# Embedding lookups for the sixteen smallest tables moved from indirect DMA to one-hot matmuls, with operand placement, semaphores and loops reworked around them

A Trainium2 kernel in raw Bass, reviewed for correctness before it was run.

## The reference

~~~python
import numpy as np
import jax
import jax.numpy as jnp
def _softmax(x, axis=-1):
    return jax.nn.softmax(x, axis=axis)
def _gelu(x):
    return jax.nn.gelu(x, approximate=True)
def _silu(x):
    return jax.nn.silu(x)
def _sigmoid(x):
    return jax.nn.sigmoid(x)
def _layernorm(x, axis=-1, eps=1e-05):
    m = jnp.mean(x, axis=axis, keepdims=True)
    v = jnp.var(x, axis=axis, keepdims=True)
    return (x - m) / jnp.sqrt(v + eps)
def _scatter_add(tgt, idx, src, axis=0):
    return tgt.at[idx].add(src)
def _segment_sum(src, seg, n):
    return jax.ops.segment_sum(src, seg, n)
kernel_name = 'mk_dlrm_tower_d1_rec_r8_8823ed'
def setup_inputs(seed: int=0):
    np.random.seed(seed)
    _w = jnp.asarray
    def _rec_inputs():
        import jax
        import jax.numpy as jnp
        _tk = jax.random.key(seed)
        dense_ctx = jax.random.normal(jax.random.fold_in(_tk, 190), (2048, 16), jnp.float32)
        ids = jnp.stack([jax.random.randint(jax.random.fold_in(_tk, 200 + f), (2048,), 0, v, jnp.int32) for f, v in enumerate([12500, 1000, 1250, 1000, 1000, 12500, 1250, 125000, 125000, 12500, 12500, 1000, 1250, 125000, 1250, 125000, 1250, 125000, 1000, 1250, 1250, 1250, 1250, 1000, 1000, 1250, 12500, 125000, 12500, 125000, 125000, 125000])], axis=1)
        tbl_0 = 0.05 * jax.random.normal(jax.random.fold_in(_tk, 500 + 0), (12500, 16), jnp.float32)
        tbl_1 = 0.05 * jax.random.normal(jax.random.fold_in(_tk, 500 + 1), (1000, 16), jnp.float32)
        tbl_2 = 0.05 * jax.random.normal(jax.random.fold_in(_tk, 500 + 2), (1250, 16), jnp.float32)
        tbl_3 = 0.05 * jax.random.normal(jax.random.fold_in(_tk, 500 + 3), (1000, 16), jnp.float32)
        tbl_4 = 0.05 * jax.random.normal(jax.random.fold_in(_tk, 500 + 4), (1000, 16), jnp.float32)
        tbl_5 = 0.05 * jax.random.normal(jax.random.fold_in(_tk, 500 + 5), (12500, 16), jnp.float32)
        tbl_6 = 0.05 * jax.random.normal(jax.random.fold_in(_tk, 500 + 6), (1250, 16), jnp.float32)
        tbl_7 = 0.05 * jax.random.normal(jax.random.fold_in(_tk, 500 + 7), (125000, 16), jnp.float32)
        tbl_8 = 0.05 * jax.random.normal(jax.random.fold_in(_tk, 500 + 8), (125000, 16), jnp.float32)
        tbl_9 = 0.05 * jax.random.normal(jax.random.fold_in(_tk, 500 + 9), (12500, 16), jnp.float32)
        tbl_10 = 0.05 * jax.random.normal(jax.random.fold_in(_tk, 500 + 10), (12500, 16), jnp.float32)
        tbl_11 = 0.05 * jax.random.normal(jax.random.fold_in(_tk, 500 + 11), (1000, 16), jnp.float32)
        tbl_12 = 0.05 * jax.random.normal(jax.random.fold_in(_tk, 500 + 12), (1250, 16), jnp.float32)
        tbl_13 = 0.05 * jax.random.normal(jax.random.fold_in(_tk, 500 + 13), (125000, 16), jnp.float32)
        tbl_14 = 0.05 * jax.random.normal(jax.random.fold_in(_tk, 500 + 14), (1250, 16), jnp.float32)
        tbl_15 = 0.05 * jax.random.normal(jax.random.fold_in(_tk, 500 + 15), (125000, 16), jnp.float32)
        tbl_16 = 0.05 * jax.random.normal(jax.random.fold_in(_tk, 500 + 16), (1250, 16), jnp.float32)
        tbl_17 = 0.05 * jax.random.normal(jax.random.fold_in(_tk, 500 + 17), (125000, 16), jnp.float32)
        tbl_18 = 0.05 * jax.random.normal(jax.random.fold_in(_tk, 500 + 18), (1000, 16), jnp.float32)
        tbl_19 = 0.05 * jax.random.normal(jax.random.fold_in(_tk, 500 + 19), (1250, 16), jnp.float32)
        tbl_20 = 0.05 * jax.random.normal(jax.random.fold_in(_tk, 500 + 20), (1250, 16), jnp.float32)
        tbl_21 = 0.05 * jax.random.normal(jax.random.fold_in(_tk, 500 + 21), (1250, 16), jnp.float32)
        tbl_22 = 0.05 * jax.random.normal(jax.random.fold_in(_tk, 500 + 22), (1250, 16), jnp.float32)
        tbl_23 = 0.05 * jax.random.normal(jax.random.fold_in(_tk, 500 + 23), (1000, 16), jnp.float32)
        tbl_24 = 0.05 * jax.random.normal(jax.random.fold_in(_tk, 500 + 24), (1000, 16), jnp.float32)
        tbl_25 = 0.05 * jax.random.normal(jax.random.fold_in(_tk, 500 + 25), (1250, 16), jnp.float32)
        tbl_26 = 0.05 * jax.random.normal(jax.random.fold_in(_tk, 500 + 26), (12500, 16), jnp.float32)
        tbl_27 = 0.05 * jax.random.normal(jax.random.fold_in(_tk, 500 + 27), (125000, 16), jnp.float32)
        tbl_28 = 0.05 * jax.random.normal(jax.random.fold_in(_tk, 500 + 28), (12500, 16), jnp.float32)
        tbl_29 = 0.05 * jax.random.normal(jax.random.fold_in(_tk, 500 + 29), (125000, 16), jnp.float32)
        tbl_30 = 0.05 * jax.random.normal(jax.random.fold_in(_tk, 500 + 30), (125000, 16), jnp.float32)
        tbl_31 = 0.05 * jax.random.normal(jax.random.fold_in(_tk, 500 + 31), (125000, 16), jnp.float32)
        _rk = jax.random.fold_in(_tk, 7)
        W_top1 = 0.0441942 * jax.random.normal(jax.random.fold_in(_tk, 801), (512, 512), jnp.float32)
        W_top2 = 0.0441942 * jax.random.normal(jax.random.fold_in(_tk, 802), (512, 256), jnp.float32)
        W_top3 = 0.0625 * jax.random.normal(jax.random.fold_in(_tk, 803), (256, 1), jnp.float32)
        b_top1 = jnp.zeros((512,), jnp.float32)
        b_top2 = jnp.zeros((256,), jnp.float32)
        return (dense_ctx, ids, tbl_0, tbl_1, tbl_2, tbl_3, tbl_4, tbl_5, tbl_6, tbl_7, tbl_8, tbl_9, tbl_10, tbl_11, tbl_12, tbl_13, tbl_14, tbl_15, tbl_16, tbl_17, tbl_18, tbl_19, tbl_20, tbl_21, tbl_22, tbl_23, tbl_24, tbl_25, tbl_26, tbl_27, tbl_28, tbl_29, tbl_30, tbl_31, W_top1, b_top1, W_top2, b_top2, W_top3)
    dense_ctx, ids, tbl_0, tbl_1, tbl_2, tbl_3, tbl_4, tbl_5, tbl_6, tbl_7, tbl_8, tbl_9, tbl_10, tbl_11, tbl_12, tbl_13, tbl_14, tbl_15, tbl_16, tbl_17, tbl_18, tbl_19, tbl_20, tbl_21, tbl_22, tbl_23, tbl_24, tbl_25, tbl_26, tbl_27, tbl_28, tbl_29, tbl_30, tbl_31, W_top1, b_top1, W_top2, b_top2, W_top3 = _rec_inputs()
    def _L0_rec_setup():
        import jax, jax.numpy as jnp
        import numpy as np
        def _pair_indices(num_fields: int):
            row, col = ([], [])
            for i in range(num_fields - 1):
                for j in range(i + 1, num_fields):
                    row.append(i)
                    col.append(j)
            return (np.asarray(row, dtype=np.int32), np.asarray(col, dtype=np.int32))
        key = jax.random.key(seed)
        B, F, D = (2048, 32, 16)
        x = jax.random.normal(key, (B, F, D), dtype=jnp.float32)
        return {'x': x}
    _L0_rec_all = _L0_rec_setup()
    _L0_rec_in = {k: v for k, v in _L0_rec_all.items() if k in ()}
    del _L0_rec_all
    return {'dense_ctx': dense_ctx, 'ids': ids, 'tbl_0': tbl_0, 'tbl_1': tbl_1, 'tbl_2': tbl_2, 'tbl_3': tbl_3, 'tbl_4': tbl_4, 'tbl_5': tbl_5, 'tbl_6': tbl_6, 'tbl_7': tbl_7, 'tbl_8': tbl_8, 'tbl_9': tbl_9, 'tbl_10': tbl_10, 'tbl_11': tbl_11, 'tbl_12': tbl_12, 'tbl_13': tbl_13, 'tbl_14': tbl_14, 'tbl_15': tbl_15, 'tbl_16': tbl_16, 'tbl_17': tbl_17, 'tbl_18': tbl_18, 'tbl_19': tbl_19, 'tbl_20': tbl_20, 'tbl_21': tbl_21, 'tbl_22': tbl_22, 'tbl_23': tbl_23, 'tbl_24': tbl_24, 'tbl_25': tbl_25, 'tbl_26': tbl_26, 'tbl_27': tbl_27, 'tbl_28': tbl_28, 'tbl_29': tbl_29, 'tbl_30': tbl_30, 'tbl_31': tbl_31, 'W_top1': W_top1, 'b_top1': b_top1, 'W_top2': W_top2, 'b_top2': b_top2, 'W_top3': W_top3}
def reference(dense_ctx, ids, tbl_0, tbl_1, tbl_2, tbl_3, tbl_4, tbl_5, tbl_6, tbl_7, tbl_8, tbl_9, tbl_10, tbl_11, tbl_12, tbl_13, tbl_14, tbl_15, tbl_16, tbl_17, tbl_18, tbl_19, tbl_20, tbl_21, tbl_22, tbl_23, tbl_24, tbl_25, tbl_26, tbl_27, tbl_28, tbl_29, tbl_30, tbl_31, W_top1, b_top1, W_top2, b_top2, W_top3):
    import jax
    import jax.numpy as jnp
    def _L0_rec_ref(x):
        import jax, jax.numpy as jnp
        import numpy as np
        def _pair_indices(num_fields: int):
            row, col = ([], [])
            for i in range(num_fields - 1):
                for j in range(i + 1, num_fields):
                    row.append(i)
                    col.append(j)
            return (np.asarray(row, dtype=np.int32), np.asarray(col, dtype=np.int32))
        num_fields = x.shape[1]
        row, col = _pair_indices(num_fields)
        return jnp.sum(x[:, row, :] * x[:, col, :], axis=2)
    e = jnp.stack([tbl_0[ids[:, 0]], tbl_1[ids[:, 1]], tbl_2[ids[:, 2]], tbl_3[ids[:, 3]], tbl_4[ids[:, 4]], tbl_5[ids[:, 5]], tbl_6[ids[:, 6]], tbl_7[ids[:, 7]], tbl_8[ids[:, 8]], tbl_9[ids[:, 9]], tbl_10[ids[:, 10]], tbl_11[ids[:, 11]], tbl_12[ids[:, 12]], tbl_13[ids[:, 13]], tbl_14[ids[:, 14]], tbl_15[ids[:, 15]], tbl_16[ids[:, 16]], tbl_17[ids[:, 17]], tbl_18[ids[:, 18]], tbl_19[ids[:, 19]], tbl_20[ids[:, 20]], tbl_21[ids[:, 21]], tbl_22[ids[:, 22]], tbl_23[ids[:, 23]], tbl_24[ids[:, 24]], tbl_25[ids[:, 25]], tbl_26[ids[:, 26]], tbl_27[ids[:, 27]], tbl_28[ids[:, 28]], tbl_29[ids[:, 29]], tbl_30[ids[:, 30]], tbl_31[ids[:, 31]]], axis=1)
    z = _L0_rec_ref(e)
    z = z.reshape(z.shape[0], -1)
    h = jnp.concatenate([z, dense_ctx], axis=1)
    h = jnp.maximum(h @ W_top1 + b_top1, 0.0)
    h = jnp.maximum(h @ W_top2 + b_top2, 0.0)
    y = h @ W_top3
    return y
_drawn_inputs = setup_inputs
def setup_inputs(seed=0):
    import zlib
    import numpy as np
    out = dict(_drawn_inputs(seed))
    spreads = {'b_top1': (0.0, 0.1), 'b_top2': (0.0, 0.1)}
    factors = {'tbl_0': 5.13,
     'tbl_1': 4.794,
     'tbl_2': 4.543,
     'tbl_3': 4.594,
     'tbl_4': 3.864,
     'tbl_5': 4.949,
     'tbl_6': 4.526,
     'tbl_7': 4.033,
     'tbl_8': 4.548,
     'tbl_9': 4.489,
     'tbl_10': 4.592,
     'tbl_11': 4.315,
     'tbl_12': 4.014,
     'tbl_13': 4.257,
     'tbl_14': 4.562,
     'tbl_15': 4.513,
     'tbl_16': 4.159,
     'tbl_17': 4.793,
     'tbl_18': 4.109,
     'tbl_19': 4.501,
     'tbl_20': 4.148,
     'tbl_21': 4.351,
     'tbl_22': 4.544,
     'tbl_23': 4.689,
     'tbl_24': 4.824,
     'tbl_25': 4.17,
     'tbl_26': 4.571,
     'tbl_27': 4.422,
     'tbl_28': 4.644,
     'tbl_29': 4.452,
     'tbl_30': 4.512,
     'tbl_31': 5.047}
    for name, (base, spread) in spreads.items():
        noise = np.random.default_rng([zlib.crc32(name.encode()), seed]).standard_normal(out[name].shape)
        drawn = base * np.exp(spread * noise) if base else spread * noise
        out[name] = jnp.asarray(drawn.astype(out[name].dtype))
    for name, factor in factors.items():
        out[name] = (out[name] * factor).astype(out[name].dtype)
    return out
~~~

## The kernel before

This version passed the check below.

~~~python
from contextlib import ExitStack
import concourse.bass as bass
from concourse import mybir
P = 128
B, F, D = 2048, 32, 16
N_DENSE, H1, H2 = 16, 512, 256
N_PAIRS = F * (F - 1) // 2
TILES = B // P
SLOTS = 8
WRAP = F // 2
CHUNK = P // F
CHUNKS = (N_PAIRS + N_DENSE) // P
LAST = N_PAIRS - (CHUNKS - 1) * P
GROUP = 2
GROUPS = TILES // GROUP
GB = GROUP * P
F32 = mybir.dt.float32
I32 = mybir.dt.int32
ALU = mybir.AluOpType
ACT = mybir.ActivationFunctionType
AX = mybir.AxisListType
FIELDS = list(range(F))
def mlp_input_rows():
    rows = []
    for k in range(1, F // 2 + 1):
        for i in range(F if k < F // 2 else F // 2):
            a, b = sorted((FIELDS[i], FIELDS[(i + k) % F]))
            rows.append(a * (2 * F - a - 1) // 2 + b - a - 1)
    return rows + list(range(N_PAIRS, N_PAIRS + N_DENSE))
def dlrm_tower(nc, dense, ids, w1_rows, tables, w1, b1, w2, b2, w3, out):
    with ExitStack() as ctx:
        def sb(name, shape, dt=F32):
            return ctx.enter_context(nc.sbuf_tensor(name, shape, dt))
        def sem(name):
            return ctx.enter_context(nc.semaphore(name))
        emb = sb("emb", [P, SLOTS, (F + WRAP) * D])
        idx = sb("idx", [P, TILES, F], I32)
        prod = sb("prod", [P, CHUNKS, P * D])
        z_last = sb("z_last", [P, 2, P])
        zT = sb("zT", [P, 2, CHUNKS, GB])
        h1T = sb("h1T", [P, H1 // P, GB])
        h2T = sb("h2T", [P, H2 // P, GB])
        y = sb("y", [1, B])
        w1_sb = sb("w1_sb", [P, CHUNKS, H1])
        w2_sb = sb("w2_sb", [P, H1 // P, H2])
        w3_sb = sb("w3_sb", [P, H2 // P])
        b1_sb = sb("b1_sb", [P, H1 // P])
        b2_sb = sb("b2_sb", [P, H2 // P])
        rows_sb = sb("rows_sb", [P, CHUNKS], I32)
        ident = sb("ident", [P, P])
        bank = ctx.enter_context(nc.psum_tensor("bank", [P, 8, 512], F32))
        Z_BANK, H1_BANK, H2_BANK, Y_BANK = 0, 2, 4, 6
        ids_loaded = sem("ids_loaded")
        rows_loaded = sem("rows_loaded")
        w1_loaded = sem("w1_loaded")
        w_loaded = sem("w_loaded")
        dense_loaded = [sem(f"dense_loaded{i}") for i in range(2)]
        ident_zeroed = sem("ident_zeroed")
        ident_ready = sem("ident_ready")
        gathered = [sem(f"gathered{i}") for i in range(SLOTS)]
        wrapped = sem("wrapped")
        prod_ready = sem("prod_ready")
        turned = sem("turned")
        last_prod = sem("last_prod")
        z_last_ready = sem("z_last_ready")
        z_copied = sem("z_copied")
        h1_ready = sem("h1_ready")
        h1_done = sem("h1_done")
        h2_ready = sem("h2_ready")
        h2_done = sem("h2_done")
        y_ready = sem("y_ready")
        y_copied = sem("y_copied")
        stored = sem("stored")
        dense_v = dense.rearrange("(t p) m -> p t m", p=P)
        def tile_turned(t):
            return (CHUNKS - 1) * (t + 2)
        block = ctx.enter_context(nc.Block())
        @block.sync
        def _(sp):
            sp.dma_start(idx[:], ids.rearrange("(t p) f -> p t f", p=P)).then_inc(ids_loaded, 16)
            sp.dma_start(rows_sb[:], w1_rows).then_inc(rows_loaded, 16)
            for t in range(2):
                sp.dma_start(z_last[:, t, LAST:P], dense_v[:, t, :]).then_inc(dense_loaded[t], 16)
            sp.dma_start(w2_sb[:], w2.rearrange("(c p) n -> p c n", p=P)).then_inc(w_loaded, 16)
            sp.dma_start(w3_sb[:], w3).then_inc(w_loaded, 16)
            sp.dma_start(b1_sb[:], b1).then_inc(w_loaded, 16)
            sp.dma_start(b2_sb[:], b2).then_inc(w_loaded, 16)
            with sp.Fori(1, TILES // 2) as j:
                for s in range(2):
                    sp.wait_ge(turned, tile_turned(2 * j + s - 2))
                    sp.dma_start(z_last[:, s, LAST:P], dense_v[:, bass.ds(2 * j + s, 1), :]
                                 ).then_inc(dense_loaded[s], 16)
            sp.wait_ge(y_copied, GROUPS)
            sp.dma_start(out.rearrange("b o -> o b"), y[:]).then_inc(stored, 16)
            sp.wait_ge(stored, 16)
        @block.gpsimd
        def _(pool):
            nc.gpsimd.memset(ident[:], 0.0).then_inc(ident_zeroed, 1)
            pool.wait_ge(ident_zeroed, 1)
            nc.gpsimd.affine_select(out=ident[:], in_=ident[:], compare_op=ALU.not_equal, fill=1.0, base=0,
                                    pattern=[[-1, P]], channel_multiplier=1).then_inc(ident_ready, 1)
            pool.wait_ge(ids_loaded, 16)
            def gather(t, s):
                if t >= SLOTS:
                    pool.wait_ge(prod_ready, 3 * (t - SLOTS + 1))
                for pos, f in enumerate(FIELDS):
                    nc.gpsimd.indirect_dma_start(
                        emb[:, s, pos * D:(pos + 1) * D], None, tables[f],
                        bass.IndirectOffsetOnAxis(ap=idx[:, t, f:f + 1], axis=0)).then_inc(gathered[s], 16)
            for t in range(TILES):
                gather(t, t % SLOTS)
                if t == 0:
                    pool.wait_ge(rows_loaded, 16)
                    for c in range(CHUNKS):
                        nc.gpsimd.indirect_dma_start(
                            w1_sb[:, c, :], None, w1,
                            bass.IndirectOffsetOnAxis(ap=rows_sb[:, c:c + 1], axis=0)).then_inc(w1_loaded, 16)
        @block.vector
        def _(dve):
            nc.vector.memset(y[:, 1:2], 0.0).then_inc(turned, CHUNKS - 1)
            nc.vector.memset(y[:, 2:3], 0.0).then_inc(z_copied, 2)
            nc.vector.memset(y[:, 3:4], 0.0).then_inc(h1_done, 2)
            def products(s, c):
                k0 = 1 + c * CHUNK
                ks = CHUNK if c < CHUNKS - 1 else CHUNK - 1
                e = emb[:, s, 0:F * D].unsqueeze(1).to_broadcast([P, ks, F * D])
                e2 = windows(s, k0, ks)
                return nc.vector.tensor_tensor(
                    prod[:, c, 0:ks * F * D].rearrange("p (k x) -> p k x", k=ks), e, e2, ALU.mult)
            def windows(s, k0, ks):
                w = emb[:, s, k0 * D:k0 * D + F * D]
                w = w.unsqueeze(1).to_broadcast([P, ks, F * D])
                ap = [list(x) for x in w.ap]
                ap[1][0] = D
                return bass.AP(tensor=w.tensor, offset=w.offset, ap=ap)
            with dve.Fori(0, TILES // SLOTS) as half:
                for s in range(SLOTS):
                    t = half * SLOTS + s
                    dve.wait_ge(gathered[s], (half + 1) * 16 * F)
                    nc.vector.tensor_copy(emb[:, s, F * D:], emb[:, s, 0:WRAP * D]).then_inc(wrapped, 1)
                    dve.wait_ge(wrapped, t + 1)
                    products(s, CHUNKS - 1)
                    half_way = (CHUNK - 1) * F * D
                    nc.vector.tensor_tensor(prod[:, CHUNKS - 1, half_way:LAST * D], emb[:, s, 0:F * D // 2],
                                            emb[:, s, F * D // 2:F * D], ALU.mult).then_inc(last_prod, 1)
                    dve.wait_ge(turned, 3 * t + 1)
                    products(s, 0).then_inc(prod_ready, 1)
                    dve.wait_ge(last_prod, t + 1)
                    nc.vector.tensor_reduce(z_last[:, s % 2, 0:LAST],
                                            prod[:, CHUNKS - 1, 0:LAST * D].rearrange("p (a d) -> p a d", d=D),
                                            AX.X, ALU.add).then_inc(z_last_ready, 1)
                    dve.wait_ge(turned, 3 * t + 2)
                    products(s, 1).then_inc(prod_ready, 1)
                    dve.wait_ge(turned, 3 * t + 3)
                    products(s, 2).then_inc(prod_ready, 1)
        @block.tensor
        def _(pe):
            def sum_chunk(t, s, c):
                pe.wait_ge(prod_ready, 3 * t + c + 1)
                v = prod[:, c, :].rearrange("p (a d) -> p d a", d=D)
                for d in range(D):
                    mm = nc.tensor.matmul(bank[:, Z_BANK + s % 2, c * P:(c + 1) * P], v[:, d, :], ident[:],
                                          start=(d == 0), stop=(d == D - 1), is_transpose=True)
                mm.then_inc(turned, 1)
            def turn_last(t, s):
                pe.wait_ge(z_last_ready, t + 1)
                pe.wait_ge(dense_loaded[s % 2], (t - s % 2) * 8 + 16)
                c = CHUNKS - 1
                nc.tensor.matmul(bank[:, Z_BANK + s % 2, c * P:(c + 1) * P], z_last[:, s % 2, :], ident[:],
                                 start=True, stop=True, is_transpose=True)
            def layer1(g, half, n):
                pe.wait_ge(h1_done, 4 * g + n + 1)
                for c in range(CHUNKS):
                    mm = nc.tensor.matmul(bank[:, H1_BANK + n % 2, 0:GB], w1_sb[:, c, n * P:(n + 1) * P],
                                          zT[:, half, c, :], start=(c == 0), stop=(c == CHUNKS - 1))
                mm.then_inc(h1_ready, 1)
            def layer2(g, m):
                if m == 0:
                    pe.wait_ge(h1_done, 4 * g + 4 + 2)
                for c in range(H1 // P):
                    mm = nc.tensor.matmul(bank[:, H2_BANK + m, 0:GB], w2_sb[:, c, m * P:(m + 1) * P],
                                          h1T[:, c, :], start=(c == 0), stop=(c == H1 // P - 1))
                mm.then_inc(h2_ready, 1)
            def layer3(g):
                pe.wait_ge(h2_done, 2 * g + 2)
                for c in range(H2 // P):
                    mm = nc.tensor.matmul(bank[0:1, Y_BANK, 0:GB], w3_sb[:, c:c + 1],
                                          h2T[:, c, :], start=(c == 0), stop=(c == H2 // P - 1))
                mm.then_inc(y_ready, 1)
            def group(g, half, mlp):
                prev = 1 - half
                t = 2 * g
                pe.wait_ge(z_copied, t + 1)
                sum_chunk(t, 0, 0)
                if mlp:
                    pe.wait_ge(z_copied, t + 2)
                    layer1(g - 1, prev, 0)
                turn_last(t, 0)
                sum_chunk(t, 0, 1)
                if mlp:
                    layer1(g - 1, prev, 1)
                sum_chunk(t, 0, 2)
                if mlp:
                    layer1(g - 1, prev, 2)
                pe.wait_ge(z_copied, t + 2)
                sum_chunk(t + 1, 1, 0)
                if mlp:
                    layer1(g - 1, prev, 3)
                turn_last(t + 1, 1)
                sum_chunk(t + 1, 1, 1)
                if mlp:
                    layer2(g - 1, 0)
                    layer2(g - 1, 1)
                sum_chunk(t + 1, 1, 2)
                if mlp:
                    layer3(g - 1)
            pe.wait_ge(ident_ready, 1)
            group(0, 0, False)
            pe.wait_ge(w1_loaded, 16 * CHUNKS)
            pe.wait_ge(w_loaded, 64)
            with pe.Fori(0, GROUPS // 2 - 1) as j:
                group(2 * j + 1, 1, True)
                group(2 * j + 2, 0, True)
            group(GROUPS - 1, 1, True)
            pe.wait_ge(z_copied, TILES + 2)
            for n in range(4):
                layer1(GROUPS - 1, 1, n)
            for m in range(2):
                layer2(GROUPS - 1, m)
            layer3(GROUPS - 1)
        @block.scalar
        def _(act):
            def copy_z(t, half, s):
                act.wait_ge(turned, tile_turned(t))
                nc.scalar.copy(zT[:, half, :, s * P:(s + 1) * P],
                               bank[:, Z_BANK + s, :].rearrange("p (c b) -> p c b", c=CHUNKS)
                               ).then_inc(z_copied, 1)
            def relu1(g, n):
                act.wait_ge(h1_ready, 4 * g + n + 1)
                nc.scalar.activation(h1T[:, n, :], bank[:, H1_BANK + n % 2, 0:GB], ACT.Relu,
                                     bias=b1_sb[:, n:n + 1]).then_inc(h1_done, 1)
            def relu2(g, m):
                act.wait_ge(h2_ready, 2 * g + m + 1)
                nc.scalar.activation(h2T[:, m, :], bank[:, H2_BANK + m, 0:GB], ACT.Relu,
                                     bias=b2_sb[:, m:m + 1]).then_inc(h2_done, 1)
            def copy_y(g):
                act.wait_ge(y_ready, g + 1)
                nc.scalar.copy(y[0:1, bass.ts(g, GB)], bank[0:1, Y_BANK, 0:GB]).then_inc(y_copied, 1)
            def group(g, half):
                relu1(g - 1, 0)
                relu1(g - 1, 1)
                copy_z(2 * g, half, 0)
                relu1(g - 1, 2)
                relu1(g - 1, 3)
                relu2(g - 1, 0)
                relu2(g - 1, 1)
                copy_z(2 * g + 1, half, 1)
                copy_y(g - 1)
            act.wait_ge(w_loaded, 64)
            copy_z(0, 0, 0)
            copy_z(1, 0, 1)
            with act.Fori(0, GROUPS // 2 - 1) as j:
                group(2 * j + 1, 1)
                group(2 * j + 2, 0)
            group(GROUPS - 1, 1)
            for n in range(4):
                relu1(GROUPS - 1, n)
            for m in range(2):
                relu2(GROUPS - 1, m)
            copy_y(GROUPS - 1)
def kernel(**inputs):
    import numpy as np
    import concourse.bacc as bacc
    from concourse.bass_utils import run_bass_kernel_spmd
    nc = bacc.Bacc("TRN2", target_bir_lowering=False, num_devices=1)
    arrays = {}
    def given(name, a):
        a = np.ascontiguousarray(a)
        arrays[name] = a
        return nc.dram_tensor(name, a.shape, mybir.dt.from_np(a.dtype), kind="ExternalInput").ap()
    rows = np.array(mlp_input_rows(), np.int32).reshape(CHUNKS, P).T
    tables = [given(f"tbl_{f}", inputs[f"tbl_{f}"]) for f in range(F)]
    args = dict(dense=given("dense", inputs["dense_ctx"]), ids=given("ids", inputs["ids"]),
                w1_rows=given("w1_rows", rows), tables=tables)
    for short, name in (("w1", "W_top1"), ("w2", "W_top2")):
        args[short] = given(short, inputs[name])
    for short, name in (("b1", "b_top1"), ("b2", "b_top2"), ("w3", "W_top3")):
        args[short] = given(short, np.asarray(inputs[name]).reshape(-1, P).T)
    out = nc.dram_tensor("y_out", (B, 1), F32, kind="ExternalOutput").ap()
    dlrm_tower(nc, out=out, **args)
    r = run_bass_kernel_spmd(nc, [arrays], core_ids=[0])
    return r.results[0]["y_out"]
~~~

## The change

The sixteen smallest tables are held in SBUF as ten slices of up to 125 rows, and their rows are selected on TensorE by one-hot matrices instead of by per-row gathers. Each fp32 table is split into three bf16 parts, so the selection runs as bf16 matmuls and a second small matmul adds the parts back to fp32 while turning the batch onto the partitions. Table pairs are pipelined across ScalarE, VectorE and TensorE with double-buffered parts and ids and a ring of five one-hot slots. ScalarE then copies the finished rows into both places of `emb` that need them, which removes the old wrap copy and half of the gathers.

~~~diff
--- before.py
+++ after.py
@@ -14,28 +14,51 @@
 GROUP = 2
 GROUPS = TILES // GROUP
 GB = GROUP * P
 F32 = mybir.dt.float32
+BF16 = mybir.dt.bfloat16
+F16 = mybir.dt.float16
 I32 = mybir.dt.int32
 ALU = mybir.AluOpType
 ACT = mybir.ActivationFunctionType
 AX = mybir.AxisListType
-FIELDS = list(range(F))
+VOCABS = [12500, 1000, 1250, 1000, 1000, 12500, 1250, 125000, 125000, 12500, 12500, 1000, 1250, 125000, 1250, 125000,
+          1250, 125000, 1000, 1250, 1250, 1250, 1250, 1000, 1000, 1250, 12500, 125000, 12500, 125000, 125000, 125000]
+SMALL = sorted(sorted(range(F), key=lambda f: VOCABS[f])[:WRAP], key=lambda f: -VOCABS[f])
+LARGE = [f for f in range(F) if f not in SMALL]
+FIELDS = SMALL + LARGE
+SLICES = 10
+ROWS = max(VOCABS[f] for f in SMALL) // SLICES
+SHORT = sum(VOCABS[f] < ROWS * SLICES for f in SMALL)
+PAIRS = len(SMALL) // 2
+PARTS = 3
+HALF = 64
+RING = 5
 def mlp_input_rows():
     rows = []
     for k in range(1, F // 2 + 1):
         for i in range(F if k < F // 2 else F // 2):
             a, b = sorted((FIELDS[i], FIELDS[(i + k) % F]))
             rows.append(a * (2 * F - a - 1) // 2 + b - a - 1)
     return rows + list(range(N_PAIRS, N_PAIRS + N_DENSE))
-def dlrm_tower(nc, dense, ids, w1_rows, tables, w1, b1, w2, b2, w3, out):
+def dlrm_tower(nc, dense, ids, small_ids, w1_rows, tables, w1, b1, w2, b2, w3, out):
     with ExitStack() as ctx:
         def sb(name, shape, dt=F32):
             return ctx.enter_context(nc.sbuf_tensor(name, shape, dt))
         def sem(name):
             return ctx.enter_context(nc.semaphore(name))
         emb = sb("emb", [P, SLOTS, (F + WRAP) * D])
         idx = sb("idx", [P, TILES, F], I32)
+        small_emb = sb("small_emb", [P, TILES, WRAP * D])
+        tab = sb("tab", [ROWS, 2 * PAIRS, SLICES, D])
+        parts = sb("parts", [ROWS, 2, 2, SLICES, HALF], BF16)
+        row_of = sb("row_of", [ROWS, SLICES])
+        row_of_int = sb("row_of_int", [ROWS, SLICES], I32)
+        ids_int = sb("ids_int", [P, 2, B], I32)
+        ids_half = sb("ids_half", [P, 2, 2, B], F16)
+        onehot = sb("onehot", [ROWS, RING, 2, B], BF16)
+        looked_up = sb("looked_up", [P, B], BF16)
+        add_parts = sb("add_parts", [P, 2 * D], BF16)
         prod = sb("prod", [P, CHUNKS, P * D])
         z_last = sb("z_last", [P, 2, P])
         zT = sb("zT", [P, 2, CHUNKS, GB])
         h1T = sb("h1T", [P, H1 // P, GB])
@@ -49,17 +72,34 @@
         rows_sb = sb("rows_sb", [P, CHUNKS], I32)
         ident = sb("ident", [P, P])
         bank = ctx.enter_context(nc.psum_tensor("bank", [P, 8, 512], F32))
         Z_BANK, H1_BANK, H2_BANK, Y_BANK = 0, 2, 4, 6
+        LOOK_BANK, SMALL_BANK = 2, 7
         ids_loaded = sem("ids_loaded")
         rows_loaded = sem("rows_loaded")
         w1_loaded = sem("w1_loaded")
         w_loaded = sem("w_loaded")
         dense_loaded = [sem(f"dense_loaded{i}") for i in range(2)]
         ident_zeroed = sem("ident_zeroed")
         ident_ready = sem("ident_ready")
+        row_of_made = sem("row_of_made")
+        row_of_ready = sem("row_of_ready")
+        add_parts_steps = sem("add_parts_steps")
+        tab_cleared = sem("tab_cleared")
+        parts_cleared = sem("parts_cleared")
+        tab_loaded = [sem(f"tab_loaded{i}") for i in range(2)]
+        small_ids_loaded = [sem(f"small_ids_loaded{i}") for i in range(2)]
+        ids_converted = sem("ids_converted")
+        first_part = sem("first_part")
+        second_part = sem("second_part")
+        rests = sem("rests")
+        onehot_made = sem("onehot_made")
+        onehot_used = sem("onehot_used")
+        look_copied = sem("look_copied")
+        parts_added = sem("parts_added")
+        small_copied = sem("small_copied")
+        small_placed = sem("small_placed")
         gathered = [sem(f"gathered{i}") for i in range(SLOTS)]
-        wrapped = sem("wrapped")
         prod_ready = sem("prod_ready")
         turned = sem("turned")
         last_prod = sem("last_prod")
         z_last_ready = sem("z_last_ready")
@@ -77,15 +117,34 @@
         block = ctx.enter_context(nc.Block())
         @block.sync
         def _(sp):
             sp.dma_start(idx[:], ids.rearrange("(t p) f -> p t f", p=P)).then_inc(ids_loaded, 16)
+            def load_table(i, loaded):
+                rows = VOCABS[SMALL[i]] // SLICES
+                sp.dma_start(tab[0:rows, i, :, :].rearrange("p c d -> p (c d)"),
+                             tables[SMALL[i]].rearrange("(p c) d -> p (c d)", c=SLICES)).then_inc(loaded, 16)
+            def load_small_ids(i, slot):
+                sp.dma_start(ids_int[:, slot, :], small_ids[bass.ds(i, 1), :].to_broadcast([P, B])
+                             ).then_inc(small_ids_loaded[slot], 16)
+            for i in range(2):
+                load_small_ids(i, i)
+                load_table(i, tab_loaded[0])
+            for i in range(2, 2 * PAIRS - SHORT):
+                load_table(i, tab_loaded[1])
+            sp.wait_ge(tab_cleared, 1)
+            for i in range(2 * PAIRS - SHORT, 2 * PAIRS):
+                load_table(i, tab_loaded[1])
             sp.dma_start(rows_sb[:], w1_rows).then_inc(rows_loaded, 16)
             for t in range(2):
                 sp.dma_start(z_last[:, t, LAST:P], dense_v[:, t, :]).then_inc(dense_loaded[t], 16)
             sp.dma_start(w2_sb[:], w2.rearrange("(c p) n -> p c n", p=P)).then_inc(w_loaded, 16)
             sp.dma_start(w3_sb[:], w3).then_inc(w_loaded, 16)
             sp.dma_start(b1_sb[:], b1).then_inc(w_loaded, 16)
             sp.dma_start(b2_sb[:], b2).then_inc(w_loaded, 16)
+            with sp.Fori(1, PAIRS) as q:
+                for i in range(2):
+                    sp.wait_ge(ids_converted, 2 * q + i - 1)
+                    load_small_ids(2 * q + i, i)
             with sp.Fori(1, TILES // 2) as j:
                 for s in range(2):
                     sp.wait_ge(turned, tile_turned(2 * j + s - 2))
                     sp.dma_start(z_last[:, s, LAST:P], dense_v[:, bass.ds(2 * j + s, 1), :]
@@ -98,13 +157,21 @@
             nc.gpsimd.memset(ident[:], 0.0).then_inc(ident_zeroed, 1)
             pool.wait_ge(ident_zeroed, 1)
             nc.gpsimd.affine_select(out=ident[:], in_=ident[:], compare_op=ALU.not_equal, fill=1.0, base=0,
                                     pattern=[[-1, P]], channel_multiplier=1).then_inc(ident_ready, 1)
+            nc.gpsimd.iota(row_of_int[:], pattern=[[1, SLICES]], base=0, channel_multiplier=SLICES).then_inc(row_of_made, 1)
+            nc.gpsimd.memset(add_parts[:], 0.0).then_inc(add_parts_steps, 1)
+            for k in range(PARTS):
+                pool.wait_ge(add_parts_steps, k + 1)
+                v = add_parts[:].rearrange("p (t d) -> p t d", t=2)
+                nc.gpsimd.affine_select(out=v, in_=v, compare_op=ALU.not_equal, fill=1.0, base=-k * D,
+                                        pattern=[[-HALF, 2], [-1, D]], channel_multiplier=1
+                                        ).then_inc(add_parts_steps, 1)
             pool.wait_ge(ids_loaded, 16)
             def gather(t, s):
                 if t >= SLOTS:
                     pool.wait_ge(prod_ready, 3 * (t - SLOTS + 1))
-                for pos, f in enumerate(FIELDS):
+                for pos, f in enumerate(LARGE, WRAP):
                     nc.gpsimd.indirect_dma_start(
                         emb[:, s, pos * D:(pos + 1) * D], None, tables[f],
                         bass.IndirectOffsetOnAxis(ap=idx[:, t, f:f + 1], axis=0)).then_inc(gathered[s], 16)
             for t in range(TILES):
@@ -119,8 +186,42 @@
         def _(dve):
             nc.vector.memset(y[:, 1:2], 0.0).then_inc(turned, CHUNKS - 1)
             nc.vector.memset(y[:, 2:3], 0.0).then_inc(z_copied, 2)
             nc.vector.memset(y[:, 3:4], 0.0).then_inc(h1_done, 2)
+            nc.vector.memset(y[:, 4:5], 0.0).then_inc(onehot_used, RING)
+            short = 2 * PAIRS - SHORT
+            nc.vector.memset(tab[P - 32:ROWS, short:, :, :], 0.0).then_inc(tab_cleared, 1)
+            nc.vector.memset(parts[:, :, :, :, PARTS * D:], 0.0).then_inc(parts_cleared, 1)
+            dve.wait_ge(row_of_made, 1)
+            nc.vector.tensor_copy(row_of[:], row_of_int[:]).then_inc(row_of_ready, 1)
+            def rest_after_first(q, slot):
+                dve.wait_ge(first_part, q + 1)
+                t = tab[:, bass.ds(2 * q, 2), :, :]
+                nc.vector.tensor_tensor(t, t, parts[:, slot, :, :, 0:D], ALU.subtract).then_inc(rests, 1)
+            def third_part(q, slot):
+                dve.wait_ge(second_part, q + 1)
+                nc.vector.tensor_tensor(parts[:, slot, :, :, 2 * D:3 * D], tab[:, bass.ds(2 * q, 2), :, :],
+                                        parts[:, slot, :, :, D:2 * D], ALU.subtract).then_inc(rests, 1)
+            def onehots(q, slot, prefetch):
+                for c in range(SLICES):
+                    dve.wait_ge(onehot_used, SLICES * q + c + 1)
+                    for i in range(2):
+                        if c == 0:
+                            dve.wait_ge(ids_converted, 2 * q + i + 1)
+                        nc.vector.tensor_scalar(onehot[:, c % RING, i, :], ids_half[0:ROWS, slot, i, :],
+                                                row_of[:, c:c + 1], None, ALU.is_equal).then_inc(onehot_made, 1)
+                    if prefetch and c == 3:
+                        rest_after_first(q + 1, 1 - slot)
+                    if prefetch and c == 7:
+                        third_part(q + 1, 1 - slot)
+            rest_after_first(0, 0)
+            third_part(0, 0)
+            dve.wait_ge(row_of_ready, 1)
+            with dve.Fori(0, PAIRS // 2 - 1) as j:
+                onehots(2 * j, 0, True)
+                onehots(2 * j + 1, 1, True)
+            onehots(PAIRS - 2, 0, True)
+            onehots(PAIRS - 1, 1, False)
             def products(s, c):
                 k0 = 1 + c * CHUNK
                 ks = CHUNK if c < CHUNKS - 1 else CHUNK - 1
                 e = emb[:, s, 0:F * D].unsqueeze(1).to_broadcast([P, ks, F * D])
@@ -135,11 +236,10 @@
                 return bass.AP(tensor=w.tensor, offset=w.offset, ap=ap)
             with dve.Fori(0, TILES // SLOTS) as half:
                 for s in range(SLOTS):
                     t = half * SLOTS + s
-                    dve.wait_ge(gathered[s], (half + 1) * 16 * F)
-                    nc.vector.tensor_copy(emb[:, s, F * D:], emb[:, s, 0:WRAP * D]).then_inc(wrapped, 1)
-                    dve.wait_ge(wrapped, t + 1)
+                    dve.wait_ge(small_placed, t + 1)
+                    dve.wait_ge(gathered[s], (half + 1) * 16 * len(LARGE))
                     products(s, CHUNKS - 1)
                     half_way = (CHUNK - 1) * F * D
                     nc.vector.tensor_tensor(prod[:, CHUNKS - 1, half_way:LAST * D], emb[:, s, 0:F * D // 2],
                                             emb[:, s, F * D // 2:F * D], ALU.mult).then_inc(last_prod, 1)
@@ -152,8 +252,9 @@
                     dve.wait_ge(turned, 3 * t + 2)
                     products(s, 1).then_inc(prod_ready, 1)
                     dve.wait_ge(turned, 3 * t + 3)
                     products(s, 2).then_inc(prod_ready, 1)
+                    dve.wait_ge(z_last_ready, t + 1)
         @block.tensor
         def _(pe):
             def sum_chunk(t, s, c):
                 pe.wait_ge(prod_ready, 3 * t + c + 1)
@@ -213,8 +314,32 @@
                     layer2(g - 1, 1)
                 sum_chunk(t + 1, 1, 2)
                 if mlp:
                     layer3(g - 1)
+            def look_up(q, slot):
+                pe.wait_ge(rests, 2 * q + 2)
+                for c in range(SLICES):
+                    pe.wait_ge(onehot_made, 2 * (SLICES * q + c) + 2)
+                    for g in range(4):
+                        for i in range(2):
+                            mm = nc.tensor.matmul(bank[i * HALF:(i + 1) * HALF, LOOK_BANK + g, :],
+                                                  parts[:, slot, i, c, :],
+                                                  onehot[:, c % RING, i, g * 512:(g + 1) * 512],
+                                                  start=(c == 0), stop=(c == SLICES - 1))
+                    mm.then_inc(onehot_used, 1)
+            def whole(q):
+                for t in range(TILES):
+                    if t % (TILES // 2) == 0:
+                        pe.wait_ge(look_copied, 2 * q + 1 + t // (TILES // 2))
+                    mm = nc.tensor.matmul(bank[:, SMALL_BANK, t * 2 * D:(t + 1) * 2 * D],
+                                          looked_up[:, t * P:(t + 1) * P], add_parts[:], start=True, stop=True)
+                mm.then_inc(parts_added, 1)
+            pe.wait_ge(parts_cleared, 1)
+            pe.wait_ge(add_parts_steps, 1 + PARTS)
+            with pe.Fori(0, PAIRS // 2) as j:
+                for slot in range(2):
+                    look_up(2 * j + slot, slot)
+                    whole(2 * j + slot)
             pe.wait_ge(ident_ready, 1)
             group(0, 0, False)
             pe.wait_ge(w1_loaded, 16 * CHUNKS)
             pe.wait_ge(w_loaded, 64)
@@ -245,9 +370,16 @@
                                      bias=b2_sb[:, m:m + 1]).then_inc(h2_done, 1)
             def copy_y(g):
                 act.wait_ge(y_ready, g + 1)
                 nc.scalar.copy(y[0:1, bass.ts(g, GB)], bank[0:1, Y_BANK, 0:GB]).then_inc(y_copied, 1)
-            def group(g, half):
+            def place_small(t, slot):
+                nc.scalar.copy(emb[:, slot, :].rearrange("p (k x) -> p k x", x=WRAP * D)[:, 0:3:2, :],
+                               small_emb[:, bass.ds(t, 1), :].to_broadcast([P, 2, WRAP * D])
+                               ).then_inc(small_placed, 1)
+            def group(g, half, slot):
+                if slot is not None:
+                    place_small(2 * g + 2, slot)
+                    place_small(2 * g + 3, slot + 1)
                 relu1(g - 1, 0)
                 relu1(g - 1, 1)
                 copy_z(2 * g, half, 0)
                 relu1(g - 1, 2)
@@ -255,15 +387,54 @@
                 relu2(g - 1, 0)
                 relu2(g - 1, 1)
                 copy_z(2 * g + 1, half, 1)
                 copy_y(g - 1)
+            def convert_ids(q, slot, i):
+                act.wait_ge(small_ids_loaded[i], 16 * q + 16)
+                nc.scalar.copy(ids_half[:, slot, i, :], ids_int[:, i, :]).then_inc(ids_converted, 1)
+            def first(q, slot):
+                nc.scalar.copy(parts[:, slot, :, :, 0:D], tab[:, bass.ds(2 * q, 2), :, :]).then_inc(first_part, 1)
+            def second(q, slot):
+                nc.scalar.copy(parts[:, slot, :, :, D:2 * D], tab[:, bass.ds(2 * q, 2), :, :]
+                               ).then_inc(second_part, 1)
+            def pair(q, slot, more):
+                if more:
+                    act.wait_ge(onehot_made, 2 * SLICES * q + 1)
+                    act.wait_ge(onehot_used, SLICES * q + RING)
+                    convert_ids(q + 1, 1 - slot, 0)
+                    first(q + 1, 1 - slot)
+                    act.wait_ge(rests, 2 * q + 3)
+                    convert_ids(q + 1, 1 - slot, 1)
+                    second(q + 1, 1 - slot)
+                act.wait_ge(onehot_used, SLICES * (q + 1) + RING)
+                for h in range(2):
+                    nc.scalar.copy(looked_up[:, h * B // 2:(h + 1) * B // 2].rearrange("p (g b) -> p g b", g=2),
+                                   bank[:, LOOK_BANK + 2 * h:LOOK_BANK + 2 * h + 2, :]).then_inc(look_copied, 1)
+                act.wait_ge(parts_added, q + 1)
+                act.nop()
+                nc.scalar.copy(small_emb[:, :, bass.ds(2 * D * q, 2 * D)],
+                               bank[:, SMALL_BANK, :].rearrange("p (t x) -> p t x", t=TILES)
+                               ).then_inc(small_copied, 1)
+            act.wait_ge(tab_loaded[0], 32)
+            first(0, 0)
+            convert_ids(0, 0, 0)
+            act.wait_ge(rests, 1)
+            second(0, 0)
+            convert_ids(0, 0, 1)
+            act.wait_ge(tab_loaded[1], 16 * (2 * PAIRS - 2))
+            with act.Fori(0, PAIRS // 2 - 1) as j:
+                pair(2 * j, 0, True)
+                pair(2 * j + 1, 1, True)
+            pair(PAIRS - 2, 0, True)
+            pair(PAIRS - 1, 1, False)
             act.wait_ge(w_loaded, 64)
+            act.wait_ge(small_copied, PAIRS)
+            for t in range(4):
+                place_small(t, t)
             copy_z(0, 0, 0)
             copy_z(1, 0, 1)
-            with act.Fori(0, GROUPS // 2 - 1) as j:
-                group(2 * j + 1, 1)
-                group(2 * j + 2, 0)
-            group(GROUPS - 1, 1)
+            for g in range(1, GROUPS):
+                group(g, g % 2, (2 * g + 2) % SLOTS if g < GROUPS - 1 else None)
             for n in range(4):
                 relu1(GROUPS - 1, n)
             for m in range(2):
                 relu2(GROUPS - 1, m)
@@ -279,9 +450,11 @@
         arrays[name] = a
         return nc.dram_tensor(name, a.shape, mybir.dt.from_np(a.dtype), kind="ExternalInput").ap()
     rows = np.array(mlp_input_rows(), np.int32).reshape(CHUNKS, P).T
     tables = [given(f"tbl_{f}", inputs[f"tbl_{f}"]) for f in range(F)]
-    args = dict(dense=given("dense", inputs["dense_ctx"]), ids=given("ids", inputs["ids"]),
+    assert [inputs[f"tbl_{f}"].shape[0] for f in range(F)] == VOCABS
+    small_ids = np.asarray(inputs["ids"]).T[SMALL]
+    args = dict(small_ids=given("small_ids", small_ids), dense=given("dense", inputs["dense_ctx"]), ids=given("ids", inputs["ids"]),
                 w1_rows=given("w1_rows", rows), tables=tables)
     for short, name in (("w1", "W_top1"), ("w2", "W_top2")):
         args[short] = given(short, inputs[name])
     for short, name in (("b1", "b_top1"), ("b2", "b_top2"), ("w3", "W_top3")):
~~~

## The check

The check is the build for the chip, then a run in the instruction-level simulator with its race detector on. The run must end, and the outputs must be finite and agree with the reference within bounds. The ways it can end:

A. it passes
B. a data race: two accesses to the same memory (SBUF, PSUM or DRAM) that nothing orders, a PSUM bank conflict among them
C. a semaphore race: a wait that different increments can meet, or an increment or clear that is not ordered with a wait and can change what the wait sees
D. deadlock or hang: instructions wait on each other for ever, whether the build finds the cycle, the simulator stops, or the run times out
E. NaN or inf turns up in an output or on the way
F. wrong values: finite, but they differ from the reference by more than the check allows
G. a read of memory that was never written or still holds another tile's data, or an access out of bounds
H. the build refuses the kernel: no space, an operand or instruction that the hardware rules do not allow, or a check of the builder such as low-precision accumulation
I. the chip stops the program with an error

## The review, before the run

**One-hot ring.** `onehot_used` starts at 5 from the memset on `y[:, 4:5]`, and PE adds one per slice. With N = 10q+c, DVE waits for N+1 before writing slot `c % RING`. That means slice N-5 has been consumed, and 10 is a multiple of 5, so slots line up across pairs. PE waits `onehot_made` ≥ 2N+2, two per slice. PE's first increment depends on DVE work after the memset, so the seed cannot be confused with it.

**Parts and tab.** `rests` is 2q+1 after the first remainder and 2q+2 after the third part. ACT's `second(q+1)` waits 2q+3; PE's `look_up(q)` waits 2q+2. `first(q+1)` overwrites the slot PE read in `look_up(q-1)`, and it waits `SLICES * q + RING`, exactly that lookup's end. The in-place subtraction on `tab` is followed by `second`, then `third_part` behind `second_part`, so the VectorE read-after-write passes through a semaphore.

**Ids.** SP reloads `ids_int` slot i for pair q after `ids_converted` ≥ 2q+i-1, which is the conversion of pair q-1. Overwriting `ids_half` waits `onehot_made` ≥ 20q+1, so every compare of pair q-1 is over. Only one DMA per `small_ids_loaded[i]` is in flight.

**Deadlock trace.** DVE stops at c=3 for `first(q+1)`, which needs pair q's first one-hot and the end of lookup q-1. Both are behind it. At c=7 it needs `second(q+1)`, which needs the remainder from c=3 and, ahead of it on ACT, `convert_ids(q + 1, 1 - slot, 1)` with its id reload. Reaching c=7 needs `onehot_used` ≥ 10q+8, which is PE finishing slice 2 of pair q. PE may do that, since pair q's parts were ready a pair earlier. The trips cover q=0..7 on DVE, ACT and PE.

**PSUM.** Lookups use banks 2–5, with the two tables on partitions 0–63 and 64–127. The Trainium skill's PSUM page clears written bits per bank and 32-partition quadrant, so the interleaved `start=(c == 0)` groups do not disturb each other. `whole(q)` waits both `look_copied` values before the next lookup overwrites these banks. Its sixteen writes to bank 7 are complete one-matmul groups in separate columns. Bank 7 is rewritten after `look_copied` of pair q+1, and ACT issues that copy after reading bank 7 for pair q. Banks 2–5 become H1/H2 banks only after `whole(7)`.

**Initialisation.** Seven tables have 100 rows per slice. The memset covers partitions 96–124 of entries 9–15, and SP waits `tab_cleared` before those DMAs. Columns 48–63 of `parts` are zeroed and PE waits for that. `tab_loaded` totals are 32 and 224, as waited.

**Numerics.** Ids reach 1249, exact in fp16. `row_of` is 10p+c, matching `"(p c) d -> p (c d)"`. One-hot selection of bf16 parts is exact, the copy to bf16 is exact, and three parts recover about 24 bits. `add_parts` is one where p = 64t+16k+d, which matches the layout.

**Placement.** `small_emb` column 32q+16i+d is position 2q+i of `FIELDS`, the order used for the W1 rows. `[:, 0:3:2, :]` fills positions 0–15 and 32–47. There are 4 + 6·2 = 16 placements. Before tile t=2g+2 is placed, ACT has passed `copy_z(2g-1)`, so tile t-8 is finished with its slot. Tiles 0–3 are placed first, so group 1 cannot starve. Gathers count 16·16 per tile, as waited.

**Removed wait.** `wrapped` also kept the next tile's chunk-3 product behind the reduce. The new `dve.wait_ge(z_last_ready, t + 1)` does this.

**Space.** The SBUF tensors total about 205.5 kB per partition, against roughly 213 kB usable.

**Least trusted place.** The ACT tail of `pair` deserves the least trust: the `act.nop()` before the register-offset copy, and bank 7's reuse, which rests on ACT program order. The older Y bank already relied on the same order. What remains is builder rules for access-pattern forms.

A 0.81, B 0.05, C 0.03, D 0.02, E 0.01, F 0.02, G 0.01, H 0.04, I 0.01

Forecast: A

## The result

The version passed the check.

## An earlier try

An earlier version of this change failed with a data race:

~~~text
RaceCondition: Single-core race (core 0)
WRITE(prod) without proper synchronization with prior op READ(prod) which is DVE instruction #187, but this WRITE is only synchronized with DVE instructions through #185.
Prior Instruction I-1211 : DVE TensorReduce wait:S[last_prod]>=R[DVE_tmp_1192] out=[dt.float32@z_last_set:[[256, 128], [1, 112]]] in=[dt.float32@prod_set+6144:[[8192, 128], [16, 112], [1, 16]]] op=AluOpType.add axis=AxisListType.X  update:S[z_last_ready]++1
Current Instruction I-1224 : DVE TensorTensor wait:S[gathered1]>=R[DVE_tmp_1199] out=[dt.float32@prod_set+6144:[[8192, 128], [1, 1536]]] in=[dt.float32@emb_set+768:[[6144, 128], [0, 3], [1, 512]], dt.float32@emb_set+976:[[6144, 128], [16, 3], [1, 512]]] op=AluOpType.mult 
~~~

From that version to this one:

~~~diff
--- before.py
+++ after.py
@@ -253,6 +253,7 @@
                     products(s, 1).then_inc(prod_ready, 1)
                     dve.wait_ge(turned, 3 * t + 3)
                     products(s, 2).then_inc(prod_ready, 1)
+                    dve.wait_ge(z_last_ready, t + 1)
         @block.tensor
         def _(pe):
             def sum_chunk(t, s, c):
@@ -390,28 +391,35 @@
             def convert_ids(q, slot, i):
                 act.wait_ge(small_ids_loaded[i], 16 * q + 16)
                 nc.scalar.copy(ids_half[:, slot, i, :], ids_int[:, i, :]).then_inc(ids_converted, 1)
-            def prefetch(q, slot):
+            def first(q, slot):
                 nc.scalar.copy(parts[:, slot, :, :, 0:D], tab[:, bass.ds(2 * q, 2), :, :]).then_inc(first_part, 1)
-                convert_ids(q, slot, 0)
-                act.wait_ge(rests, 2 * q + 1)
+            def second(q, slot):
                 nc.scalar.copy(parts[:, slot, :, :, D:2 * D], tab[:, bass.ds(2 * q, 2), :, :]
                                ).then_inc(second_part, 1)
-                convert_ids(q, slot, 1)
             def pair(q, slot, more):
                 if more:
                     act.wait_ge(onehot_made, 2 * SLICES * q + 1)
                     act.wait_ge(onehot_used, SLICES * q + RING)
-                    prefetch(q + 1, 1 - slot)
+                    convert_ids(q + 1, 1 - slot, 0)
+                    first(q + 1, 1 - slot)
+                    act.wait_ge(rests, 2 * q + 3)
+                    convert_ids(q + 1, 1 - slot, 1)
+                    second(q + 1, 1 - slot)
                 act.wait_ge(onehot_used, SLICES * (q + 1) + RING)
                 for h in range(2):
                     nc.scalar.copy(looked_up[:, h * B // 2:(h + 1) * B // 2].rearrange("p (g b) -> p g b", g=2),
                                    bank[:, LOOK_BANK + 2 * h:LOOK_BANK + 2 * h + 2, :]).then_inc(look_copied, 1)
                 act.wait_ge(parts_added, q + 1)
+                act.nop()
                 nc.scalar.copy(small_emb[:, :, bass.ds(2 * D * q, 2 * D)],
                                bank[:, SMALL_BANK, :].rearrange("p (t x) -> p t x", t=TILES)
                                ).then_inc(small_copied, 1)
             act.wait_ge(tab_loaded[0], 32)
-            prefetch(0, 0)
+            first(0, 0)
+            convert_ids(0, 0, 0)
+            act.wait_ge(rests, 1)
+            second(0, 0)
+            convert_ids(0, 0, 1)
             act.wait_ge(tab_loaded[1], 16 * (2 * PAIRS - 2))
             with act.Fori(0, PAIRS // 2 - 1) as j:
                 pair(2 * j, 0, True)
~~~

## Which parts matter

Each of these was run through the same check:

- the change without its part at lines 102 to 123 (from `pool.wait_ge(ids_loaded, 16)`) of the kernel before: deadlocked ("DeadlockException: Deadlock detected! / simulate(): machine quiescent with 7 timeline(s) still parked — deadlock: /   core 0 I-1906: parked on SemWait { wait: SyncWait { sync_type: semaphore, id: 112, ant_name: Some("parts_cleared"), wait_mode: sem_ge_imm, wait_value: Some(1), wait_reg: None }, receive_overhead_ns: 12 }")

## Why

**The reduce and the next tile's product on `prod`.** This is the one ordering that an earlier try decides. The tool reported a `WRITE(prod)` by a TensorTensor against a `READ(prod)` by a TensorReduce, both on VectorE. The reduce reads chunk 3 of `prod` into `z_last`. The next tile's `products(s, CHUNKS - 1)` rewrites that chunk.

The kernel before had no direct wait between them. It had a `tensor_copy` for the wrap columns, placed after the reduce in VectorE order, followed by `dve.wait_ge(wrapped, t + 1)`. That wait also covered every earlier VectorE instruction. The new placement on ScalarE made the copy needless, and the cover went with it.

The remaining waits do not replace it. In tile t the last one on PE is `dve.wait_ge(turned, 3 * t + 3)`. With the seed of 3, that value means three sums for each of the tiles before t, so it says nothing about tile t's reduce. The reduce itself waits on `last_prod`, which fits the message that the write was synchronized only through #185 while the read was #187. The passing version ends each tile with `dve.wait_ge(z_last_ready, t + 1)`, which the reduce itself increments.

**One-hot ring.** `onehot_used` starts at 5. Slice N = 10q + c waits for N + 1, which means slice N - 5 has been read by PE. Ten is a multiple of five, so `c % RING` carries on across pairs. A larger seed would allow an overwrite before use (not run).

**Split of the tables.** For pair q, `rests` reaches 2q + 1 after the first subtraction and 2q + 2 after the second. ScalarE waits `2 * q + 3` before `second(q + 1, ...)`, and PE waits `2 * q + 2` before `look_up(q)`. The third part also comes before pair q's one-hots in VectorE order, so PE's wait on `onehot_made` for slice 0 stands behind it as well. `first(q + 1)` reuses the `parts` slot of pair q - 1 after `SLICES * q + RING`, which is 5 + 10q and so the end of that lookup.

**PSUM reuse.** `whole(q)` waits for both `look_copied` increments before PE goes on to the next lookup in banks 2 to 5. Bank 7 is rewritten only after `look_copied` reaches 2q + 3. ScalarE issues that copy after its bank 7 read for pair q.

**Unwritten memory.** Seven tables fill 100 of 125 rows. The memset of `tab[P - 32:ROWS, short:, :, :]` clears the rest, and SP waits for `tab_cleared` before loading rows 96 to 99 over it. Columns 48 to 63 of `parts` are also cleared. The simulator fills unwritten memory with NaN, and leaving out either clear with its wait would have ScalarE's copies of `tab` or the matmuls on `parts` read memory that was never written (not run).

**The part left out.** Without the part at lines 102 to 123, the run stopped with an instruction parked on `parts_cleared`. The waiter is `pe.wait_ge(parts_cleared, 1)`, ahead of PE's lookup loop. The only increment is on the memset of `parts`, in the VectorE set-up ahead of its one-hot loop, and that set-up was gone. This shows that the halves of the change depend on each other. It tests none of the finer counts.

**Not settled.** Between the two tries, the `prefetch` sequence was also reordered and `act.nop()` was added. No run separates these from the new wait, so it is not shown whether either was needed.

## On a chip

The pass does not show the interleaved `start=(c == 0)` groups on a chip: the two tables share banks 2 to 5 on partitions 0–63 and 64–127. The Trainium skill's PSUM page reports, as measured on trn2, that such a start clears the written bits only in the quadrants it writes, which supports the layout. No chip run of this kernel is shown.

## The review in hindsight

The forecast of A was right. The step that the earlier try bears out was "`wrapped` also kept the next tile's chunk-3 product behind the reduce". It asked what else the deleted wait had been ordering, and found the replacement in `dve.wait_ge(z_last_ready, t + 1)`. The earlier try failed on exactly that pair of accesses.

The deadlock trace has a real looseness. It says that `first(q+1)` needs "pair q's first one-hot and the end of lookup q-1. Both are behind it." At c = 3, VectorE has waited only for `onehot_used` ≥ 10q + 4, while the end of lookup q - 1 is 10q + 5. The last slice may still be outstanding.

`first(q + 1, ...)` also sits behind `convert_ids(q + 1, 1 - slot, 0)` and the tail of the previous `pair`, which the trace leaves out. The conclusion survives. All one-hots of pair q - 1 have been issued, `whole(q - 1)` needs only ScalarE and PE, and SP's id reload needs only a conversion for pair q.

The review named the tail of `pair` as least trusted, where the only recorded race was on `prod`.

## What to carry to other kernels

When a change deletes an instruction together with its semaphore wait, list everything that the wait ordered, not only the data it was named for. Here a wait on a copy also kept a later VectorE write behind an earlier VectorE read of the same buffer, and losing it was a reported race although both accesses were on one engine. Attach the replacement wait to the increment of the very instruction that reads the buffer, and check with real counts that no other wait already covers it.
